# A change to a kernel

A Trainium2 kernel in raw Bass. Each change is traced through the code before it is run; then its result is given, and at the end why.

## The inputs

From the reference program:

~~~python
kernel_name = 'mk_conv_preact_d1_conv_nchw256_r2_0708f7'
_drawn_inputs = setup_inputs
def setup_inputs(seed: int=0):
    np.random.seed(seed)
    _w = jnp.asarray
    def _rec_inputs():
        import jax
        import jax.numpy as jnp
        _gk = jax.random.key(seed)
        x = 7.22e-05 + 1 * jax.random.normal(jax.random.fold_in(_gk, 1), (32, 128, 32, 32), jnp.float32)
        return x
    x = _rec_inputs()
    def _L0_conv_setup():
        import jax, jax.numpy as jnp
        import numpy as np
        EPS = 1e-05
        def _bn(x, gamma, beta, axes, ch_shape):
            mean = jnp.mean(x, axis=axes, keepdims=True)
            var = jnp.var(x, axis=axes, keepdims=True)
            xn = (x - mean) * jax.lax.rsqrt(var + EPS)
            return xn * gamma.reshape(ch_shape) + beta.reshape(ch_shape)
        key = jax.random.key(seed)
        ks = jax.random.split(key, 5)
        b, d, n1, n2 = (32, 128, 32, 32)
        k_dim, h, v = (16, 4, 32)
        n = n1 * n2
        m = n
        std_kv = 1.0 / np.sqrt(d)
        std_q = 1.0 / np.sqrt(d * k_dim)
        return {'x': jax.random.normal(ks[0], (b, d, n1, n2), jnp.float32), 'Wq': jax.random.normal(ks[1], (k_dim * h, d), jnp.float32) * std_q, 'Wk': jax.random.normal(ks[2], (k_dim, d), jnp.float32) * std_kv, 'Wv': jax.random.normal(ks[3], (v, d), jnp.float32) * std_kv, 'E': jax.random.normal(ks[4], (n, m, k_dim), jnp.float32), 'gamma_v': jnp.ones((m,), jnp.float32), 'beta_v': jnp.zeros((m,), jnp.float32), 'gamma_q': jnp.ones((k_dim,), jnp.float32), 'beta_q': jnp.zeros((k_dim,), jnp.float32)}
    _L0_conv_all = _L0_conv_setup()
    _L0_conv_in = {k: v for k, v in _L0_conv_all.items() if k in ('Wq', 'Wk', 'Wv', 'E', 'gamma_v', 'beta_v', 'gamma_q', 'beta_q')}
    del _L0_conv_all
    return {'x': x, 'L0_conv_Wq': _L0_conv_in['Wq'], 'L0_conv_Wk': _L0_conv_in['Wk'], 'L0_conv_Wv': _L0_conv_in['Wv'], 'L0_conv_E': _L0_conv_in['E'], 'L0_conv_gamma_v': _L0_conv_in['gamma_v'], 'L0_conv_beta_v': _L0_conv_in['beta_v'], 'L0_conv_gamma_q': _L0_conv_in['gamma_q'], 'L0_conv_beta_q': _L0_conv_in['beta_q']}
def setup_inputs(seed=0):
    import zlib
    import numpy as np
    out = dict(_drawn_inputs(seed))
    spreads = {'L0_conv_gamma_v': (1.0, 0.2),
     'L0_conv_beta_v': (0.0, 0.1),
     'L0_conv_gamma_q': (1.0, 0.2),
     'L0_conv_beta_q': (0.0, 0.1)}
    factors = {'L0_conv_Wk': 8.0}
    for name, (base, spread) in spreads.items():
        noise = np.random.default_rng([zlib.crc32(name.encode()), seed]).standard_normal(out[name].shape)
        drawn = base * np.exp(spread * noise) if base else spread * noise
        out[name] = jnp.asarray(drawn.astype(out[name].dtype))
    for name, factor in factors.items():
        out[name] = (out[name] * factor).astype(out[name].dtype)
    return out
~~~

## The kernel

This version passes the check below. Parts that the changes do not touch are left out, as marked.

~~~python
import concourse.bass as bass
from concourse import mybir
from contextlib import ExitStack
def lambda_conv_kernel(nc: bass.Bass, x, Wq, Wk, Wv, E, gamma_v, beta_v, gamma_q, beta_q, out):
    f32 = mybir.dt.float32
    f32r = mybir.dt.float32r
    ALU = mybir.AluOpType
    ACT = mybir.ActivationFunctionType
    AX = mybir.AxisListType
    P = 128
    B, C, H, W = x.shape
    D = C
    J = H * W // D
    N = H * W
    KD = Wk.shape[0]
    NH = Wq.shape[0] // KD
    V = Wv.shape[0]
    A = P // V
    G = B // A
    BV = B * V
    BH = B * NH
    QC, KC = KD * NH, KD
    PC = QC + KC + V
    TN = P // KD
    TILES = N // TN
    PAIRS = TILES // 2
    HALF = P // 2
    BANK = 512
    MJ = J // 2
    BC = BV // 2
    NP = 7
    PPB = 4
    BLOCKS = PAIRS // PPB
    BN = PPB * 2 * TN
    QT = 4
    GB = 4
    SLOTS = 2 * GB
    BATCHES = [(0, GB // 2), (GB // 2, GB // 2)] + [(b, GB) for b in range(GB, B, GB)]
    QS = 3
    GN_C = C // 32
    EPS = 1e-5
    ctx = ExitStack()
    def sb(name, shape, dt=f32, stack=ctx):
        return stack.enter_context(nc.sbuf_tensor(name, shape, dt))
    with ctx:
        same_k = sb("same_k", [P, P])
        row_mask = sb("row_mask", [P, TN])
        fold = sb("fold", [P, KD])
        ones = sb("ones", [P, 1])
        inv_p = sb("inv_p", [P, 1])
        gam_v = sb("gam_v", [P, J])
        bet_v = sb("bet_v", [P, J])
        gam_q = sb("gam_q", [P, 1])
        bet_q = sb("bet_q", [P, 1])
        gn_out = sb("gn_out", [P, SLOTS, 2, 2, 3])
        gn_half = sb("gn_half", [P, SLOTS, 2, 3])
        gn_tot = sb("gn_tot", [P, SLOTS, 3])
        gn_var = sb("gn_var", [P, SLOTS])
        gn_sq = sb("gn_sq", [P, SLOTS])
        gn_bias = sb("gn_bias", [P, SLOTS])
        gn_rstd = sb("gn_rstd", [P, SLOTS])
        minus_half = sb("minus_half", [P, SLOTS])
        q_stats = sb("q_stats", [P, KD, A, 6])
        v_mv = sb("v_mv", [P, J, 2])
        v_var = sb("v_var", [P, J])
        v_rstd = sb("v_rstd", [P, J])
        v_scale = sb("v_scale", [P, J])
        v_tmp = sb("v_tmp", [P, J])
        v_shift = sb("v_shift", [P, J])
        q_mv = sb("q_mv", [P, KD, 2])
        q_in = sb("q_in", [P, 2, TN, KD])
        q_sq = sb("q_sq", [P, KD])
        q_out = sb("q_out", [P, 2])
        q_tmp = sb("q_tmp", [P, 4])
        q_scale = sb("q_scale", [P, 1])
        q_shift = sb("q_shift", [P, 1])
        inv_sum = sb("inv_sum", [P, B // TN])
        e_nat = sb("e_nat", [P, 2, 2 * TN, J * KD])
        s_buf = sb("s_buf", [P, 2, MJ, TN, KD])
        e_hi = sb("e_hi", [P, NP, MJ, TN, KD], f32r)
        e_lo = sb("e_lo", [P, NP, MJ, TN, KD], f32r)
        early = ExitStack()
        top_level = sb("top_level", [P, J // 2, G, KD], stack=early)
        level = sb("level", [P, J // 2, G, KD], stack=early)
        early.close()
        content = sb("content", [P, BV])
        early = ExitStack()
        bn6 = sb("bn6", [P, SLOTS, 2, 2, 3], stack=early)
        v_stats = sb("v_stats", [P, J, A, 6], stack=early)
        early.close()
        q_blk = sb("q_blk", [P, 2 * QT, BH])
        early = ExitStack()
        ident = sb("ident", [P, P], stack=early)
        group_avg = sb("group_avg", [P, P], stack=early)
        w_rows = sb("w_rows", [PC, D], stack=early)
        w_cols = sb("w_cols", [D, PC], stack=early)
        early.close()
        head = sb("head", [P, BC])
        early = ExitStack()
        keys = sb("keys", [P, J, G, A, KD], stack=early)
        early.close()
        res = sb("res", [P, G * NH, 2 * BN])
        early = ExitStack()
        exp_sum = sb("exp_sum", [P, B * KD], stack=early)
        lam_diag = sb("lam_diag", [P, BV], stack=early)
        key_max = sb("key_max", [P, G, KD], stack=early)
        key_top = sb("key_top", [P, 1], stack=early)
        key_diag = sb("key_diag", [P, P], stack=early)
        key_spread = sb("key_spread", [P, G, KD], stack=early)
        ones_sq = sb("ones_sq", [P, P], stack=early)
        early.close()
        q_diag = sb("q_diag", [P, 2, B * NH * TN])
        qn = sb("qn", [P, 2, BH])
        early = ExitStack()
        v_nat = sb("v_nat", [P, J, BV], stack=early)
        inner = ExitStack()
        x_in = sb("x_in", [P, SLOTS, J * D], stack=inner)
        x_t = sb("x_t", [D, 2, J * C], stack=inner)
        q_nat = sb("q_nat", [P, QS, J, KD, G, NH], stack=inner)
        inner.close()
        t_raw = sb("t_raw", [P, 3, MJ, BC], stack=early)
        early.close()
        b_lo = sb("b_lo", [P, J, BV], f32r)
        t_lo = sb("t_lo", [P, 3, MJ, BC], f32r)
        v_hi = sb("v_hi", [P, NP, MJ, BC], f32r)
        pos = sb("pos", [P, 2, BV])
        ps_a = ctx.enter_context(nc.psum_tensor("ps_a", [P, 2, BV], f32))
        ps_b = ctx.enter_context(nc.psum_tensor("ps_b", [P, 2, BV], f32))
        q_dram = nc.dram_tensor("q_dram", (C, A, J * KD, G * NH), f32).ap()
        bank_a, bank_b, bank_c = ps_a[:, 0, 0:BANK], ps_a[:, 0, BANK:BV], ps_a[:, 1, 0:BANK]
        bank_d = ps_a[:, 1, BANK:BV]
        sum_ps, q_ps = ps_b[:, 0, P:P + B // TN], ps_b[:, 0, 0:2]
        gn_ps = ps_b[:, 0, 0:GB * 12]
        turned_ps, spread_ps = ps_b[:, 0, 0:P], ps_b[:, 0, P:2 * P]
        V_HI_SLOT = [0, 2, 3, 1, 4, 6, 5]
        B12_HI_SLOT, B12_LO_SLOT = 1, 6
        FIRST_SLOTS = ((0, 1, 2, 3), (0, 1, 4, 5))
        def raw_block(t, half, col):
            return t[:, half * MJ:(half + 1) * MJ, col * BC:(col + 1) * BC]
        def value_raw(i):
            return (raw_block(v_nat, 0, 0), t_raw[:, 1], t_raw[:, 0], raw_block(v_nat, 0, 1),
                    raw_block(v_nat, 1, 0), t_raw[:, 2], raw_block(v_nat, 1, 1))[i]
        def value_lo(i):
            return (raw_block(b_lo, 0, 0), t_lo[:, 1], t_lo[:, 0], raw_block(b_lo, 0, 1),
                    raw_block(b_lo, 1, 0), t_lo[:, 2], raw_block(b_lo, 1, 1))[i]
        def value_hi(i):
            return v_hi[:, V_HI_SLOT[i]]
        def e_block(slot, tile, half):
            return e_nat[:, slot, tile * TN:(tile + 1) * TN, half * MJ * KD:(half + 1) * MJ * KD
                         ].rearrange("p n (j k) -> p j n k", j=MJ)
        def e_source(i, slot):
            return (e_block(slot, 0, 0), s_buf[:, 1], s_buf[:, 0], e_block(slot, 1, 0),
                    e_block(slot, 0, 1), e_block(slot, 1, 1), e_block(slot, 0, 1))[i]
        def first_block(n, slot):
            return e_block(slot, n % 2, n // 2)
        BANK_OF = (bank_a, bank_a, bank_b, bank_a, bank_c, bank_a, bank_b)
        STARTS = (True, False, True, False, True, False, False)
        STOPS = (False, False, False, False, True, True, True)
        def slots(k):
            b, count = BATCHES[k]
            return slice(b % SLOTS, b % SLOTS + count)
        def sem(name):
            return ctx.enter_context(nc.semaphore(name))
        x_loaded = [sem(f"x_loaded{i}") for i in range(SLOTS)]
        weights_loaded = sem("weights_loaded")
        params_loaded = sem("params_loaded")
        memsets = sem("memsets")
        consts = sem("consts")
# ... lines 169 to 174 left out
        gn_read = sem("gn_read")
        x_normed = sem("x_normed")
        x_transposed = sem("x_transposed")
# ... lines 178 to 181 left out
        q_stats_done = sem("q_stats_done")
# ... lines 183 to 194 left out
        v_rstd_ready = sem("v_rstd_ready")
# ... lines 196 to 228 left out
        res_stored = sem("res_stored")
        x_v = x.rearrange("b c y z -> c b (y z)")
        e_v = E.rearrange("n (p j) k -> p n (j k)", j=J)
        x_q = x.rearrange("b (h v) y z -> v (b h) (y z)", v=V)
        out_q = out.rearrange("b (h v) y z -> v (b h) (y z)", v=V)
        q_dram_v = q_dram.rearrange("c a p f -> p (c a) f")
        block = ctx.enter_context(nc.Block())
        @block.sync
        def _(sp):
            def load_x(b, i):
                sp.dma_start(x_in[:, i, :], x_v[:, bass.ds(b, 1), :]).then_inc(x_loaded[i], 16)
            def held(value):
                return value if isinstance(value, int) else sp.snap(value)
            def load_e(p, slot):
                for h in range(2):
                    n = held(p * (2 * TN) + h * TN)
                    sp.dma_start(e_nat[:, slot, h * TN:(h + 1) * TN],
                                 e_v[:, bass.ds(n, TN), :]).then_inc(e_loaded[slot], 16)
            def load_q(m, buf):
                sp.dma_start(q_blk[:, buf * QT:(buf + 1) * QT, :].rearrange("p c (a f) -> p (c a) f", a=A),
                             q_dram_v[:, bass.ds(held(m * (QT * A)), QT * A), :]).then_inc(q_blk_loaded[buf], 16)
            def load_res(blk):
                at, col = held(blk * BN), held((blk % 2) * BN)
                for a in range(A):
                    sp.dma_start(res[a * V:(a + 1) * V, :, bass.ds(col, BN)],
                                 x_q[:, a * G * NH:(a + 1) * G * NH, bass.ds(at, BN)]).then_inc(res_loaded, 16)
            def store_res(blk, quadrants=range(A)):
                at, col = held(blk * BN), held((blk % 2) * BN)
                for a in quadrants:
                    sp.dma_start(out_q[:, a * G * NH:(a + 1) * G * NH, bass.ds(at, BN)],
                                 res[a * V:(a + 1) * V, :, bass.ds(col, BN)]).then_inc(res_stored, 16)
            def store_q(a):
                sp.wait_ge(proj_read, 8 * a + 8)
                sp.dma_start(q_dram[:, a], q_nat[:, a % QS].rearrange("p j k g h -> p (j k) (g h)")
                             ).then_inc(q_stored[a % QS], 16)
            for i in range(GB // 2):
                load_x(i, i)
            sp.dma_start(w_rows[0:QC, :], Wq).then_inc(weights_loaded, 16)
            sp.dma_start(w_rows[QC:QC + KC, :], Wk).then_inc(weights_loaded, 16)
            sp.dma_start(w_rows[QC + KC:PC, :], Wv).then_inc(weights_loaded, 16)
            for i in range(GB // 2, SLOTS):
                load_x(i, i)
            sp.dma_start(gam_v[:, :], gamma_v.rearrange("(p j) -> p j", j=J)).then_inc(params_loaded, 16)
            sp.dma_start(bet_v[:, :], beta_v.rearrange("(p j) -> p j", j=J)).then_inc(params_loaded, 16)
            for n in range(TN):
                sp.dma_start(gam_q[n * KD:(n + 1) * KD, :], gamma_q.rearrange("(k a) -> k a", a=1)).then_inc(params_loaded, 16)
                sp.dma_start(bet_q[n * KD:(n + 1) * KD, :], beta_q.rearrange("(k a) -> k a", a=1)).then_inc(params_loaded, 16)
            for a in range(A - 1):
                for i in range(G):
                    sp.wait_ge(x_transposed, 8 * a + i + 1)
                    load_x(8 * (a + 1) + i, i)
                    if a > 0 and i == 2:
                        store_q(a - 1)
            load_e(0, 0)
            load_e(1, 1)
            store_q(A - 2)
            store_q(A - 1)
            for i in range(QS):
                sp.wait_ge(q_stored[i], 16 * len(range(i, A, QS)))
            sp.wait_ge(v_var_ready, 1)
            load_q(0, 0)
            load_q(1, 1)
            sp.wait_ge(lam_summed, 1)
            load_res(0)
            load_res(1)
            def pair_loads(p, i, blk, first, last):
                if not (last and i >= PPB - 2):
                    sp.wait_ge(e_lo_ready, p * NP + NP)
                    load_e(p + 2, i % 2)
                if i == 1 and not first:
                    sp.wait_ge(res_added, blk * PPB)
                    store_res(blk - 1)
                if i == 2 and not first and not last:
                    sp.wait_ge(res_stored, blk * (16 * A))
                    load_res(blk + 1)
                if i % 2 == 1 and not last:
                    sp.wait_ge(qn_ready, p * 2 + 2)
                    load_q(blk * 2 + i // 2 + 2, i // 2)
            for i in range(PPB):
# ... lines 308 to 313 left out
            for a in range(A):
                sp.wait_ge(res_added, PAIRS - 1 + a + 1)
                store_res(BLOCKS - 1, quadrants=[a])
            sp.wait_ge(res_stored, BLOCKS * 16 * A)
        @block.gpsimd
        def _(pool):
            steps = [0]
            def link(ins):
                steps[0] += 1
                ins.then_inc(pool_step, 1)
                pool.wait_ge(pool_step, steps[0])
            pool.memset(ident[:], 0.0).then_inc(memsets, 1)
            pool.memset(group_avg[:], 1.0 / (4 * GN_C)).then_inc(memsets, 1)
            pool.memset(row_mask[:], 1.0).then_inc(memsets, 1)
            pool.memset(ones[:], 1.0).then_inc(consts, 1)
            pool.memset(inv_p[:], 1.0 / P).then_inc(consts, 1)
            pool.memset(minus_half[:], -0.5).then_inc(consts, 1)
            pool.wait_ge(memsets, 3)
            pool.affine_select(out=ident[:], in_=ident[:], compare_op=ALU.not_equal, fill=1.0, base=0,
# ... lines 333 to 344 left out
            def norm_images(k):
                sl = slots(k)
                pool.wait_ge(gn_read, k + 1)
                link(pool.tensor_tensor(gn_half[:, sl], gn_out[:, sl, 0], gn_out[:, sl, 1], ALU.add))
                link(pool.tensor_tensor(gn_tot[:, sl], gn_half[:, sl, 0], gn_half[:, sl, 1], ALU.add))
                link(pool.tensor_tensor(gn_sq[:, sl], gn_tot[:, sl, 1], gn_tot[:, sl, 1], ALU.mult))
                link(pool.tensor_scalar(gn_var[:, sl], gn_tot[:, sl, 2], 4.0 / (J * D), EPS, ALU.mult, ALU.add))
                link(pool.tensor_tensor(gn_var[:, sl], gn_var[:, sl], gn_tot[:, sl, 0], ALU.add))
                link(pool.tensor_tensor(gn_var[:, sl], gn_var[:, sl], gn_sq[:, sl], ALU.subtract))
                link(pool.tensor_tensor(gn_rstd[:, sl], gn_var[:, sl], minus_half[:, sl], ALU.pow))
                link(pool.tensor_tensor(gn_bias[:, sl], gn_tot[:, sl, 1], gn_rstd[:, sl], ALU.mult))
                link(pool.tensor_scalar(gn_bias[:, sl], gn_bias[:, sl], -1.0, 0.0, ALU.mult, ALU.add))
                for i in range(sl.start, sl.stop):
                    xi = x_in[:, i, :]
                    pool.tensor_scalar(xi, xi, gn_rstd[:, i:i + 1], gn_bias[:, i:i + 1],
                                       ALU.mult, ALU.add).then_inc(x_normed, 1)
            def shift_keys(a):
                pool.wait_ge(key_spread_ready, a + 1)
                pool.tensor_tensor(keys[:, :, :, a], keys[:, :, :, a], key_spread[:].unsqueeze(1).to_broadcast([P, J, G, KD]),
                                   ALU.subtract).then_inc(keys_shifted, 1)
            def sum_keys(a):
                pool.wait_ge(keys_exp, a + 1)
                if a > 0:
                    pool.wait_ge(exp_summed, a)
                link(pool.tensor_tensor(level[:], keys[:, 0:4, :, a], keys[:, 4:8, :, a], ALU.add))
                link(pool.tensor_tensor(level[:, 0:2], level[:, 0:2], level[:, 2:4], ALU.add))
                of_a = exp_sum[:].rearrange("p (g a k) -> p g a k", a=A, k=KD)[:, :, a]
                pool.tensor_tensor(of_a, level[:, 0], level[:, 1], ALU.add).then_inc(exp_summed, 1)
            def values_rstd():
                pool.wait_ge(v_var_ready, 1)
                link(pool.tensor_scalar(v_var[:], v_mv[:, :, 1], EPS, None, ALU.add))
                pool.tensor_tensor(v_rstd[:], v_var[:], minus_half[:], ALU.pow).then_inc(v_rstd_ready, 1)
            def queries_rstd():
                pool.wait_ge(q_var_ready, 1)
                pool.tensor_tensor(q_tmp[:, 1:2], q_tmp[:, 0:1], minus_half[:, 0:1], ALU.pow).then_inc(q_rstd_ready, 1)
            def e_sums(p, slot, loads, first=False):
                pool.wait_ge(e_loaded[slot], loads)
                if not first:
                    pool.wait_ge(e_lo_ready, p * NP - NP + 3)
                pool.tensor_tensor(s_buf[:, 0], e_block(slot, 1, 0), e_block(slot, 1, 1), ALU.add).then_inc(s_ready, 1)
                pool.wait_ge(s_ready, p * 4 - 7)
                pool.tensor_tensor(s_buf[:, 1], s_buf[:, 0], e_block(slot, 0, 0), ALU.subtract).then_inc(s_ready, 1)
                a21 = e_block(slot, 1, 0)
                pool.tensor_tensor(a21, e_block(slot, 0, 0), a21, ALU.subtract).then_inc(s_ready, 1)
            def e_last_sum(p, slot):
                pool.wait_ge(e_lo_ready, p * NP + 5)
                pool.wait_ge(s_ready, p * 4 - 6)
                a12 = e_block(slot, 0, 1)
                pool.tensor_tensor(a12, a12, s_buf[:, 1], ALU.subtract).then_inc(s_ready, 1)
            def diag(t, slot):
                pool.wait_ge(qn_ready, t + 1)
                pool.tensor_tensor(q_diag[:, slot].rearrange("p (q n) -> p q n", n=TN),
                                   qn[:, slot].unsqueeze(2).to_broadcast([P, BH, TN]),
                                   row_mask[:].unsqueeze(1).to_broadcast([P, BH, TN]),
                                   ALU.mult).then_inc(q_diag_ready, 1)
            for k in range(len(BATCHES)):
                norm_images(k)
                if k == 4:
                    shift_keys(0)
                if k == 6:
                    shift_keys(1)
                    sum_keys(0)
            shift_keys(2)
            sum_keys(1)
            values_rstd()
            pool.memset(lam_diag[:], 0.0).then_inc(lam_zeroed, 1)
            sum_keys(2)
            sum_keys(3)
            queries_rstd()
            def diags(p):
                diag(p * 2, 0)
                diag(p * 2 + 1, 1)
            def pair(p, i, last):
                if not last:
                    nxt = (i + 1) % 2
                    e_sums(p + 1, nxt, ((p + 1) // 2) * 32 + 32)
                pool.wait_ge(queried, p)
                diags(p)
                if not last:
                    e_last_sum(p + 1, nxt)
# ... lines 425 to 438 left out
        def _(act):
            act.wait_ge(w_transposed, 1)
            nc.scalar.activation(w_cols[:], ps_a[:, 0, 0:PC], ACT.Copy).then_inc(w_ready, 1)
            def read_xt(b, i, first):
                act.wait_ge(x_transposed, b + 1)
                if not (first and i < 2):
                    act.wait_ge(projected, b - 1)
                nc.scalar.activation(x_t[:, i % 2], ps_a[:, i % 2], ACT.Copy).then_inc(xt_ready, 1)
            def read_proj(b, a, i, slot):
                act.wait_ge(projected, b + 1)
                pr = ps_b[:, i % 2].rearrange("p (j f) -> p j f", f=P)
                nc.scalar.activation(v_nat[:, :, i * P + a * V:i * P + (a + 1) * V],
                                     pr[:, :, QC + KC:PC], ACT.Copy).then_inc(values_read, 1)
                nc.scalar.activation(keys[:, :, i, a],
                                     pr[:, :, QC:QC + KC], ACT.Copy)
                nc.scalar.activation(q_nat[:, slot, :, :, i, :],
                                     pr[:, :, 0:QC].rearrange("p j (k h) -> p j k h", h=NH),
                                     ACT.Copy).then_inc(proj_read, 1)
            def exp_keys(a):
                act.wait_ge(keys_shifted, a + 1)
                nc.scalar.activation(keys[:, :, :, a], keys[:, :, :, a], ACT.Exp).then_inc(keys_exp, 1)
            def first_hi(p, n):
                if n == 0:
                    act.wait_ge(e_loaded[p], 32)
                if p == 1 and n < 2:
                    act.wait_ge(half_done, 1)
                ins = nc.scalar.activation(e_hi[:, FIRST_SLOTS[p][n]], first_block(n, p), ACT.Copy)
                ins.then_inc(e_hi_ready, 1 if n < 3 else 4)
            def split_hi(p, i, slot):
                if i == 0:
# ... lines 469 to 471 left out
                if isinstance(p, int) and p == 2:
                    if i < 2:
                        act.wait_ge(half_done, 2)
                    elif i < 6:
                        act.wait_ge(first_summed, 4 if i < 4 else 8)
                else:
                    act.wait_ge(product_done, p * NP - 3 * NP + i + 1)
                nc.scalar.activation(e_hi[:, i], e_source(i, slot), ACT.Copy).then_inc(e_hi_ready, 1)
            def values_hi(j):
                s = (0, 4)[j // MJ]
                nc.scalar.activation(v_hi[:, s:s + 2, j % MJ], v_nat[:, j].rearrange("p (c v) -> p c v", c=2), ACT.Identity,
                                     bias=v_shift[:, j:j + 1], scale=v_scale[:, j:j + 1]).then_inc(v_hi_ready, 1)
            def normalise(j):
                act.wait_ge(v_hi_ready, j + 1)
                nc.scalar.activation(v_nat[:, j], v_nat[:, j], ACT.Identity, bias=v_shift[:, j:j + 1],
                                     scale=v_scale[:, j:j + 1]).then_inc(v_normed_act, 1)
            def t_hi(i, n):
                act.wait_ge(t_ready, n)
                nc.scalar.activation(value_hi(i), value_raw(i), ACT.Copy).then_inc(t_hi_ready, 1)
            for a in range(A):
                if a >= QS:
                    act.wait_ge(q_stored[a % QS], 16 * (a // QS))
                    act.wait_ge(q_stats_done, a - QS + 1)
                for i in range(G):
                    read_xt(8 * a + i, i, a == 0)
# ... lines 497 to 509 left out
            act.wait_ge(q_stored[1], 16)
            act.wait_ge(q_stats_done, 2)
            for j in range(MJ, J):
                values_hi(j)
# ... lines 514 to 516 left out
            act.wait_ge(lam_spread, 1)
            nc.scalar.activation(content[:], ps_b[:, 1], ACT.Copy).then_inc(content_ready, 1)
            def norm_q(t, slot, off):
                nc.scalar.activation(qn[:, slot].rearrange("p (g a h) -> p g a h", g=G, a=A),
                                     q_blk[:, off].rearrange("p (a g h) -> p g a h", g=G, a=A),
                                     ACT.Identity, bias=q_shift[:], scale=q_scale[:]).then_inc(qn_ready, 1)
            def norm_queries(p, i):
                if i % 2 == 0:
                    act.wait_ge(q_blk_loaded[i // 2], (p // PPB) * 16 + 16)
                for t in range(2):
                    if not (isinstance(p, int) and p == 0):
                        act.wait_ge(q_diag_ready, p * 2 - 1 + t)
                    norm_q(p * 2 + t, t, (i % 4) * 2 + t)
            def pair(p, i, last):
                split_hi(p, 6, i % 2)
                norm_queries(p, i)
                if not last:
                    for n in range(NP - 1):
                        split_hi(p + 1, n, (i + 1) % 2)
            act.wait_ge(q_stored[0], 32)
            act.wait_ge(q_stats_done, A)
            t_hi(1, 2)
            t_hi(2, 2)
# ... lines 540 to 555 left out
        def _(dve):
            steps = [0]
            def link(ins):
                steps[0] += 1
                ins.then_inc(dve_step, 1)
                dve.wait_ge(dve_step, steps[0])
            dve.wait_ge(consts, 6)
            link(nc.vector.tensor_reduce(fold[:], ident[:].rearrange("p (m k) -> p k m", k=KD), AX.X, ALU.add))
            nc.vector.tensor_copy(same_k[:].rearrange("p (m k) -> p m k", k=KD),
                                  fold[:].unsqueeze(1).to_broadcast([P, TN, KD])).then_inc(same_k_ready, 1)
            def gn_moments(k):
                sl = slots(k)
                for s in range(sl.start, sl.stop):
                    dve.wait_ge(x_loaded[s], 16 * (BATCHES[k][0] // SLOTS + 1))
                    for half in range(2):
                        ins = nc.vector.bn_stats(bn6[:, s, half].rearrange("p e s -> p (e s)"), x_in[:, s, half * BANK:(half + 1) * BANK])
                link(ins)
                sets = bn6[:, sl].rearrange("p b h e s -> p (b h e) s")
                nc.vector.tensor_tensor(sets[:, :, 0], sets[:, :, 1], sets[:, :, 1], ALU.mult).then_inc(gn_stats, 1)
            def gn_finish(k):
                sl = slots(k)
                dve.wait_ge(gn_summed, k + 1)
                nc.vector.tensor_copy(gn_out[:, sl].rearrange("p b h e s -> p (b h e s)"),
                                      gn_ps[:, 0:12 * BATCHES[k][1]]).then_inc(gn_read, 1)
            def value_stats(a):
                dve.wait_ge(values_read, 8 * a + 8)
                for j in range(J):
                    of_a = v_nat[:, j].rearrange("p (g a v) -> p g a v", a=A, v=V)[:, :, a]
                    ins = nc.vector.bn_stats(v_stats[:, j, a], of_a)
                return ins
            def some_query_stats(a, ks):
                dve.wait_ge(proj_read, 8 * a + 8)
                for k in ks:
                    ins = nc.vector.bn_stats(q_stats[:, k, a], q_nat[:, a % QS, :, k].rearrange("p j g h -> p j (g h)"))
                return ins
            def query_stats(a):
                some_query_stats(a, range(KD)).then_inc(q_stats_done, 1)
            def split_lo(p, i, slot):
                dve.wait_ge(e_hi_ready, p * NP + i + 1)
                nc.vector.tensor_tensor(e_lo[:, i], e_source(i, slot), e_hi[:, i].bitcast(f32),
                                        ALU.subtract).then_inc(e_lo_ready, 1)
            def first_lo(p, n):
                dve.wait_ge(e_hi_ready, p * NP + (n + 1 if n < 3 else NP))
                nc.vector.tensor_tensor(e_lo[:, FIRST_SLOTS[p][n]], first_block(n, p), e_hi[:, FIRST_SLOTS[p][n]].bitcast(f32),
                                        ALU.subtract).then_inc(e_lo_ready, 1 if n < 3 else 4)
            def value_split_lo(i):
                nc.vector.tensor_tensor(value_lo(i), value_raw(i), value_hi(i).bitcast(f32),
                                        ALU.subtract).then_inc(v_lo_ready, 1)
            def t_split_lo(i, n):
                dve.wait_ge(t_hi_ready, n)
                nc.vector.tensor_tensor(value_lo(i), value_raw(i), value_hi(i).bitcast(f32),
                                        ALU.subtract).then_inc(t_lo_ready, 1)
            def keys_max(a):
                dve.wait_ge(proj_read, 8 * a + 8)
                if a > 0:
                    dve.wait_ge(key_max_turned, a)
                link(nc.vector.tensor_tensor(top_level[:], keys[:, 0:4, :, a], keys[:, 4:8, :, a], ALU.max))
                link(nc.vector.tensor_tensor(top_level[:, 0:2], top_level[:, 0:2], top_level[:, 2:4], ALU.max))
                nc.vector.tensor_tensor(key_max[:], top_level[:, 0], top_level[:, 1], ALU.max).then_inc(key_max_ready, 1)
            def keys_top(a):
                dve.wait_ge(key_max_turned, a + 1)
                link(nc.vector.tensor_reduce(key_top[:], turned_ps, AX.X, ALU.max))
                if a > 0:
                    dve.wait_ge(key_top_spread, a)
                nc.vector.tensor_scalar(key_diag[:], ident[:], key_top[:], None, ALU.mult).then_inc(key_diag_ready, 1)
            def copy_key_top(a):
                dve.wait_ge(key_top_spread, a + 1)
                if a > 0:
                    dve.wait_ge(keys_shifted, a)
                nc.vector.tensor_copy(key_spread[:].rearrange("p g k -> p (g k)"), spread_ps).then_inc(key_spread_ready, 1)
            def group(a):
                value_stats(a)
                keys_max(a)
                keys_top(a)
                copy_key_top(a)
            def evacuate_head(p):
                dve.wait_ge(product_done, p * NP - 2 * NP + 1)
                nc.vector.tensor_tensor(head[:], bank_a, content[:, 0:BC], ALU.add).then_inc(evacuated, 1)
            def evacuate_a(p, n, to, cols):
                dve.wait_ge(product_done, p * NP - 2 * NP + n)
                nc.vector.tensor_tensor(to, bank_a, content[:, cols], ALU.add).then_inc(evacuated, 1)
            left, right = slice(0, BC), slice(BC, BV)
            def evacuate_u2(p):
                evacuate_a(p, 2, pos[:, 0, right], right)
            def evacuate_u3(p):
                evacuate_a(p, 4, pos[:, 1, right], right)
            def evacuate_c22(p):
                dve.wait_ge(evacuated, p * NP + 3)
                nc.vector.tensor_tensor(pos[:, 1, right], bank_b, pos[:, 1, right], ALU.add).then_inc(evacuated, 1)
            def evacuate_c11(p):
                dve.wait_ge(product_done, p * NP - 2 * NP + 5)
                dve.wait_ge(evacuated, p * NP + 1)
                nc.vector.tensor_tensor(pos[:, 0, left], bank_c, head[:], ALU.add).then_inc(evacuated, 1)
            def evacuate_c21(p):
                evacuate_a(p, 6, pos[:, 1, left], left)
            def evacuate_c12(p):
                dve.wait_ge(product_done, p * NP - 2 * NP + 7)
                dve.wait_ge(evacuated, p * NP + 2)
                nc.vector.tensor_tensor(pos[:, 0, right], bank_b, pos[:, 0, right], ALU.add).then_inc(evacuated, 1)
            def evacuate_first(p):
                for n, (bank, t, cols) in enumerate(((bank_d, 1, right), (bank_c, 1, left), (bank_a, 0, left),
                                                     (bank_b, 0, right))):
                    dve.wait_ge(first_summed, p * 4 + n + 1)
                    if n == 0 and p == 1:
                        dve.wait_ge(queried, 1)
                    nc.vector.tensor_tensor(pos[:, t, cols], bank, content[:, cols], ALU.add
                                            ).then_inc(evacuated, 4 if n == 0 else 1)
            def add_out(p, new_block, each=False):
                if new_block:
# ... lines 665 to 675 left out
            def lam_scale():
                dve.wait_ge(lam_summed, 1)
                link(nc.vector.reciprocal(inv_sum[:], sum_ps))
                dve.wait_ge(lam_zeroed, 1)
                for g in range(G):
                    s, half = g // 2, g % 2
                    rows = slice(half * HALF, (half + 1) * HALF)
                    nc.vector.scalar_tensor_tensor(
                        lam_diag[rows, g * P:(g + 1) * P].rearrange("p (a v) -> p a v", v=V),
                        ps_b[rows, s // 2, (s % 2) * BANK:(s % 2) * BANK + P].rearrange("p (a v) -> p a v", v=V),
                        inv_sum[rows, s:s + 1], row_mask[rows, half * A:(half + 1) * A].unsqueeze(2).to_broadcast([HALF, A, V]),
                        ALU.mult, ALU.mult).then_inc(lam_masked, 1)
            def query_moments():
                dve.wait_ge(q_stats_done, A)
                for k in range(KD):
                    ins = nc.vector.bn_aggr(q_mv[:, k], q_stats[:, k].rearrange("p a s -> p (a s)"))
                link(ins)
                link(nc.vector.tensor_tensor(q_sq[:], q_mv[:, :, 0], q_mv[:, :, 0], ALU.mult))
                link(nc.vector.tensor_tensor(q_sq[:], q_sq[:], q_mv[:, :, 1], ALU.add))
                nc.vector.tensor_copy(q_in[:, 0], q_mv[:, :, 0].unsqueeze(1).to_broadcast([P, TN, KD]))
                nc.vector.tensor_copy(q_in[:, 1], q_sq[:].unsqueeze(1).to_broadcast([P, TN, KD])).then_inc(q_moments, 1)
            def query_affine():
                dve.wait_ge(q_averaged, 1)
                link(nc.vector.tensor_copy(q_out[:], q_ps))
                link(nc.vector.tensor_tensor(q_tmp[:, 2:3], q_out[:, 0:1], q_out[:, 0:1], ALU.mult))
                link(nc.vector.tensor_tensor(q_tmp[:, 0:1], q_out[:, 1:2], q_tmp[:, 2:3], ALU.subtract))
                nc.vector.tensor_scalar(q_tmp[:, 0:1], q_tmp[:, 0:1], EPS, None, ALU.add).then_inc(q_var_ready, 1)
                dve.wait_ge(q_rstd_ready, 1)
                link(nc.vector.tensor_tensor(q_scale[:], q_tmp[:, 1:2], gam_q[:], ALU.mult))
                link(nc.vector.tensor_tensor(q_tmp[:, 3:4], q_out[:, 0:1], q_scale[:], ALU.mult))
                nc.vector.tensor_tensor(q_shift[:], bet_q[:], q_tmp[:, 3:4], ALU.subtract).then_inc(q_affine, 1)
            between = {4: lambda: group(0), 5: lambda: query_stats(0), 6: lambda: group(1), 7: lambda: query_stats(1),
                       8: lambda: (group(2), query_stats(2))}
            for k in range(len(BATCHES)):
                gn_moments(k)
                gn_finish(k)
                if k in between:
                    between[k]()
            for n in range(4):
                first_lo(0, n)
            link(value_stats(A - 1))
            for j in range(J):
                ins = nc.vector.bn_aggr(v_mv[:, j], v_stats[:, j].rearrange("p a s -> p (a s)"))
            ins.then_inc(v_var_ready, 1)
            keys_max(A - 1)
            dve.wait_ge(v_rstd_ready, 1)
            dve.wait_ge(params_loaded, 16 * (2 + 2 * TN))
            link(nc.vector.tensor_tensor(v_scale[:], v_rstd[:], gam_v[:], ALU.mult))
            link(nc.vector.tensor_tensor(v_tmp[:], v_mv[:, :, 0], v_scale[:], ALU.mult))
            link(nc.vector.tensor_tensor(v_shift[:], bet_v[:], v_tmp[:], ALU.subtract))
            nc.vector.tensor_copy(v_tmp[:], v_shift[:]).then_inc(v_affine, 1)
            keys_top(A - 1)
            dve.wait_ge(key_top_spread, A)
            dve.wait_ge(keys_shifted, A - 1)
# ... lines 730 to 761 left out
            evacuate_first(0)
            some_query_stats(A - 1, range(KD // 2, KD)).then_inc(q_stats_done, 1)
            query_moments()
            t_split_lo(1, 1)
# ... lines 766 to 808 left out
        def _(pe):
            pe.wait_ge(consts, 4)
            pe.wait_ge(weights_loaded, 16 * 3)
            nc.tensor.transpose(ps_a[:, 0, 0:PC], w_rows[:], ident[0:PC, 0:PC]).then_inc(w_transposed, 1)
            pe.wait_ge(consts, 6)
            def gn_average(k, reads):
                pe.wait_ge(gn_stats, k + 1)
                if reads:
                    pe.wait_ge(proj_read, reads)
                nc.tensor.matmul(gn_ps[:, 0:12 * BATCHES[k][1]], group_avg[:],
                                 bn6[:, slots(k)].rearrange("p b h e s -> p (b h e s)"), start=True, stop=True).then_inc(gn_summed, 1)
            def transpose_image(b, i):
                pe.wait_ge(x_normed, b + 1)
                if b >= 2:
                    pe.wait_ge(xt_ready, b - 1)
                for j in range(J):
                    ins = nc.tensor.transpose(ps_a[:, i % 2, j * C:(j + 1) * C], x_in[:, i, j * D:(j + 1) * D], ident[:])
                ins.then_inc(x_transposed, 1)
            def project(b, i):
                pe.wait_ge(xt_ready, b + 1)
                if b == 0 or i % GB == 2:
                    pe.wait_ge(gn_read, 2 if b == 0 else min(b // GB + 3, len(BATCHES)))
                if b >= 2:
                    pe.wait_ge(proj_read, b - 1)
                for j in range(J):
                    ins = nc.tensor.matmul(ps_b[:, i % 2, j * P:j * P + PC], x_t[:, i % 2, j * C:(j + 1) * C], w_cols[:],
                                           start=True, stop=True)
                ins.then_inc(projected, 1)
            def turn_key_max(a, reads):
                pe.wait_ge(key_max_ready, a + 1)
                pe.wait_ge(proj_read, reads)
                nc.tensor.transpose(turned_ps, key_max[:].rearrange("p g k -> p (g k)"), ident[:]).then_inc(key_max_turned, 1)
            def spread_key_top(a):
                pe.wait_ge(ones_ready, 1)
                pe.wait_ge(key_diag_ready, a + 1)
                nc.tensor.matmul(spread_ps, ones_sq[:], key_diag[:], start=True, stop=True).then_inc(key_top_spread, 1)
            gn_average(0, 0)
            pe.wait_ge(gn_read, 1)
            pe.wait_ge(w_ready, 1)
            for a in range(A):
                for i in range(G):
                    b = 8 * a + i
                    transpose_image(b, i)
                    if b == 0:
                        gn_average(1, 0)
                    if i == 5 and a > 0:
                        spread_key_top(a - 1)
                        pe.wait_ge(key_spread_ready, a)
                    if b > 0:
                        project(b - 1, (i - 1) % G)
                    if i == 4 and a > 0:
                        turn_key_max(a - 1, b - 1)
                    if i == 2:
                        gn_average(2 * a + 2, b - 1)
                    if i == 6 and a < A - 1:
                        gn_average(2 * a + 3, b - 1)
            project(B - 1, G - 1)
            turn_key_max(A - 1, B)
            spread_key_top(A - 1)
            def lambda_half(half):
                if half == 0:
                    pe.wait_ge(keys_exp, A)
                for j in range(half * MJ, half * MJ + MJ):
                    if j < MJ:
                        pe.wait_ge(v_normed, j + 1)
                    else:
                        pe.wait_ge(v_normed_act, j - MJ + 1)
                    for s in range(B // TN):
                        for h in range(2):
                            g = 2 * s + h
                            ins = nc.tensor.matmul(ps_b[h * HALF:(h + 1) * HALF, s // 2, (s % 2) * BANK:(s % 2) * BANK + P],
                                                   keys[:, j, g].rearrange("p a k -> p (a k)"), v_nat[:, j, g * P:(g + 1) * P],
                                                   start=(j == 0), stop=(j == J - 1))
                ins.then_inc(lam_half, 1)
            def sum_lambdas():
                pe.wait_ge(exp_summed, A)
                for s in range(B // TN):
                    ins = nc.tensor.matmul(sum_ps[:, s:s + 1], exp_sum[:, s * P:(s + 1) * P], ones[:], start=True, stop=True)
                ins.then_inc(lam_summed, 1)
            def spread_content():
                pe.wait_ge(same_k_ready, 1)
                pe.wait_ge(lam_masked, G)
                for s in range(B // TN):
                    cols = slice(s * TN * V, (s + 1) * TN * V)
                    ins = nc.tensor.matmul(ps_b[:, 1, cols], same_k[:], lam_diag[:, cols], start=True, stop=True)
                ins.then_inc(lam_spread, 1)
            def average_queries():
                pe.wait_ge(q_moments, 1)
                pe.wait_ge(lam_masked, G)
                pe.wait_ge(content_ready, 1)
                for s in range(2):
                    ins = nc.tensor.matmul(q_ps[:, s:s + 1], q_in[:, s].rearrange("p n k -> p (n k)"), inv_p[:],
                                           start=True, stop=True)
                ins.then_inc(q_averaged, 1)
            EVACUATED_BEFORE = (-1, 1, 0, 2, -2, 3, 4)
# ... lines 904 to 974 left out
            def pair(p, first=False):
                product(p, 0, first)
                query(p - 1)
                for i in range(1, NP):
                    product(p, i, first)
# ... lines 980 to 985 left out
_INS = ["x", "L0_conv_Wq", "L0_conv_Wk", "L0_conv_Wv", "L0_conv_E", "L0_conv_gamma_v", "L0_conv_beta_v",
        "L0_conv_gamma_q", "L0_conv_beta_q"]
def kernel(**inputs):
# ... lines 989 to 994 left out
    for name in _INS:
        a = _np.ascontiguousarray(inputs[name])
        arrays[f"in_{name}"] = a
        args.append(nc.dram_tensor(f"in_{name}", a.shape, _mybir.dt.from_np(a.dtype), kind="ExternalInput").ap())
    shape = arrays["in_x"].shape
    args.append(nc.dram_tensor("out_dram", shape, _mybir.dt.float32, kind="ExternalOutput").ap())
# ... lines 1001 to 1004 left out
~~~

## The check

Each version is built for the chip and then run in the instruction-level simulator with its race detector on. The run must end, and the outputs must be finite and agree with the reference within bounds. A version can fail by a data race, a semaphore race, a deadlock, NaN or inf, wrong values, a read of memory that it has not written, or a refusal by the build. The simulator fills memory that was never written with NaN and refuses most reads of bytes that still belong to an earlier tile. The race detector takes semaphore waits and drains, with what follows from them, as order. Queue order serves between TensorE's matmuls and transposes, except in the row-tile case below; on another engine it does not order a compute instruction's write after an earlier compute instruction's read, whatever the distance. It also counts as data races, when nothing orders them, two engines on one PSUM bank and 32-partition quadrant, reads included; two matmuls from different row tiles of one tiling mode into one bank and quadrant; and two Pool instructions in which different Q7 cores both read or both write the same 16 partitions, the cores being counted from each operand's start partition. A wait on an engine's compute instruction covers its earlier compute instructions. Most reads of SBUF or PSUM bytes last written under another tensor's name are refused, padding included.

## Change 1, to the kernel above

~~~diff
--- before.py
+++ after.py
@@ -34,7 +34,8 @@
     BN = PPB * 2 * TN
     QT = 4
     GB = 4
-    SLOTS = 2 * GB
+    SLOTS = 3 * GB
+    MAIN = 2 * GB
     BATCHES = [(0, GB // 2), (GB // 2, GB // 2)] + [(b, GB) for b in range(GB, B, GB)]
     QS = 3
     GN_C = C // 32
@@ -52,8 +53,6 @@
         bet_v = sb("bet_v", [P, J])
         gam_q = sb("gam_q", [P, 1])
         bet_q = sb("bet_q", [P, 1])
-        gn_out = sb("gn_out", [P, SLOTS, 2, 2, 3])
-        gn_half = sb("gn_half", [P, SLOTS, 2, 3])
         gn_tot = sb("gn_tot", [P, SLOTS, 3])
         gn_var = sb("gn_var", [P, SLOTS])
         gn_sq = sb("gn_sq", [P, SLOTS])
@@ -77,6 +76,9 @@
         inv_sum = sb("inv_sum", [P, B // TN])
         e_nat = sb("e_nat", [P, 2, 2 * TN, J * KD])
         s_buf = sb("s_buf", [P, 2, MJ, TN, KD])
+        early = ExitStack()
+        x_more = sb("x_more", [P, SLOTS - MAIN, J * D], stack=early)
+        early.close()
         e_hi = sb("e_hi", [P, NP, MJ, TN, KD], f32r)
         e_lo = sb("e_lo", [P, NP, MJ, TN, KD], f32r)
         early = ExitStack()
@@ -87,6 +89,8 @@
         early = ExitStack()
         bn6 = sb("bn6", [P, SLOTS, 2, 2, 3], stack=early)
         v_stats = sb("v_stats", [P, J, A, 6], stack=early)
+        gn_out = sb("gn_out", [P, SLOTS, 2, 2, 3], stack=early)
+        gn_half = sb("gn_half", [P, SLOTS, 2, 3], stack=early)
         early.close()
         q_blk = sb("q_blk", [P, 2 * QT, BH])
         early = ExitStack()
@@ -114,7 +118,7 @@
         early = ExitStack()
         v_nat = sb("v_nat", [P, J, BV], stack=early)
         inner = ExitStack()
-        x_in = sb("x_in", [P, SLOTS, J * D], stack=inner)
+        x_main = sb("x_main", [P, MAIN, J * D], stack=inner)
         x_t = sb("x_t", [D, 2, J * C], stack=inner)
         q_nat = sb("q_nat", [P, QS, J, KD, G, NH], stack=inner)
         inner.close()
@@ -156,6 +160,8 @@
         BANK_OF = (bank_a, bank_a, bank_b, bank_a, bank_c, bank_a, bank_b)
         STARTS = (True, False, True, False, True, False, False)
         STOPS = (False, False, False, False, True, True, True)
+        def x_in(s):
+            return x_main[:, s] if s < MAIN else x_more[:, s - MAIN]
         def slots(k):
             b, count = BATCHES[k]
             return slice(b % SLOTS, b % SLOTS + count)
@@ -236,7 +242,7 @@
         @block.sync
         def _(sp):
             def load_x(b, i):
-                sp.dma_start(x_in[:, i, :], x_v[:, bass.ds(b, 1), :]).then_inc(x_loaded[i], 16)
+                sp.dma_start(x_in(i), x_v[:, bass.ds(b, 1), :]).then_inc(x_loaded[i], 16)
             def held(value):
                 return value if isinstance(value, int) else sp.snap(value)
             def load_e(p, slot):
@@ -273,12 +279,11 @@
             for n in range(TN):
                 sp.dma_start(gam_q[n * KD:(n + 1) * KD, :], gamma_q.rearrange("(k a) -> k a", a=1)).then_inc(params_loaded, 16)
                 sp.dma_start(bet_q[n * KD:(n + 1) * KD, :], beta_q.rearrange("(k a) -> k a", a=1)).then_inc(params_loaded, 16)
-            for a in range(A - 1):
-                for i in range(G):
-                    sp.wait_ge(x_transposed, 8 * a + i + 1)
-                    load_x(8 * (a + 1) + i, i)
-                    if a > 0 and i == 2:
-                        store_q(a - 1)
+            for b in range(B - SLOTS):
+                sp.wait_ge(x_transposed, b + 1)
+                load_x(b + SLOTS, b % SLOTS)
+                if b % G == 2 and b > G:
+                    store_q(b // G - 1)
             load_e(0, 0)
             load_e(1, 1)
             store_q(A - 2)
@@ -355,7 +360,7 @@
                 link(pool.tensor_tensor(gn_bias[:, sl], gn_tot[:, sl, 1], gn_rstd[:, sl], ALU.mult))
                 link(pool.tensor_scalar(gn_bias[:, sl], gn_bias[:, sl], -1.0, 0.0, ALU.mult, ALU.add))
                 for i in range(sl.start, sl.stop):
-                    xi = x_in[:, i, :]
+                    xi = x_in(i)
                     pool.tensor_scalar(xi, xi, gn_rstd[:, i:i + 1], gn_bias[:, i:i + 1],
                                        ALU.mult, ALU.add).then_inc(x_normed, 1)
             def shift_keys(a):
@@ -373,7 +378,7 @@
             def values_rstd():
                 pool.wait_ge(v_var_ready, 1)
                 link(pool.tensor_scalar(v_var[:], v_mv[:, :, 1], EPS, None, ALU.add))
-                pool.tensor_tensor(v_rstd[:], v_var[:], minus_half[:], ALU.pow).then_inc(v_rstd_ready, 1)
+                pool.tensor_tensor(v_rstd[:], v_var[:], minus_half[:, 0:J], ALU.pow).then_inc(v_rstd_ready, 1)
             def queries_rstd():
                 pool.wait_ge(q_var_ready, 1)
                 pool.tensor_tensor(q_tmp[:, 1:2], q_tmp[:, 0:1], minus_half[:, 0:1], ALU.pow).then_inc(q_rstd_ready, 1)
@@ -568,7 +573,7 @@
                 for s in range(sl.start, sl.stop):
                     dve.wait_ge(x_loaded[s], 16 * (BATCHES[k][0] // SLOTS + 1))
                     for half in range(2):
-                        ins = nc.vector.bn_stats(bn6[:, s, half].rearrange("p e s -> p (e s)"), x_in[:, s, half * BANK:(half + 1) * BANK])
+                        ins = nc.vector.bn_stats(bn6[:, s, half].rearrange("p e s -> p (e s)"), x_in(s)[:, half * BANK:(half + 1) * BANK])
                 link(ins)
                 sets = bn6[:, sl].rearrange("p b h e s -> p (b h e) s")
                 nc.vector.tensor_tensor(sets[:, :, 0], sets[:, :, 1], sets[:, :, 1], ALU.mult).then_inc(gn_stats, 1)
@@ -822,12 +827,12 @@
                 if b >= 2:
                     pe.wait_ge(xt_ready, b - 1)
                 for j in range(J):
-                    ins = nc.tensor.transpose(ps_a[:, i % 2, j * C:(j + 1) * C], x_in[:, i, j * D:(j + 1) * D], ident[:])
+                    ins = nc.tensor.transpose(ps_a[:, i % 2, j * C:(j + 1) * C], x_in(b % SLOTS)[:, j * D:(j + 1) * D], ident[:])
                 ins.then_inc(x_transposed, 1)
             def project(b, i):
                 pe.wait_ge(xt_ready, b + 1)
-                if b == 0 or i % GB == 2:
-                    pe.wait_ge(gn_read, 2 if b == 0 else min(b // GB + 3, len(BATCHES)))
+                if i % GB == 0:
+                    pe.wait_ge(gn_read, min(b // GB + 3, len(BATCHES)))
                 if b >= 2:
                     pe.wait_ge(proj_read, b - 1)
                 for j in range(J):
@@ -851,6 +856,7 @@
                     transpose_image(b, i)
                     if b == 0:
                         gn_average(1, 0)
+                        gn_average(2, 0)
                     if i == 5 and a > 0:
                         spread_key_top(a - 1)
                         pe.wait_ge(key_spread_ready, a)
@@ -858,10 +864,8 @@
                         project(b - 1, (i - 1) % G)
                     if i == 4 and a > 0:
                         turn_key_max(a - 1, b - 1)
-                    if i == 2:
-                        gn_average(2 * a + 2, b - 1)
-                    if i == 6 and a < A - 1:
-                        gn_average(2 * a + 3, b - 1)
+                    if i % GB == 0 and 0 < b < B - GB:
+                        gn_average(b // GB + 2, b - 1)
             project(B - 1, G - 1)
             turn_key_max(A - 1, B)
             spread_key_top(A - 1)
~~~

### Trace

1. The diff, hunk by hunk.
- `SLOTS` goes 8 to 12 and `MAIN = 8` is new; `slots(k)` and the `gn_*` shapes follow.
- `gn_out` and `gn_half` move into the `bn6`/`v_stats` early stack, under `q_blk`.
- `x_more` [P, 4, 1024] is placed over `e_hi` and `e_lo`.
- `x_in` becomes `x_main` (8 slots) plus a helper `x_in(s)`.
- SP: one loop over 20 images replaces the nested one; `store_q` is re-placed.
- Pool: `xi = x_in(i)`, and `minus_half[:, 0:J]`.
- DVE: only the `bn_stats` operand changes.
- PE: the transpose operand; the `gn_read` wait moves to `i % GB == 0`; `gn_average(2, 0)` joins b = 0; later averages go to `i % GB == 0`, after `turn_key_max`.

2. Constants: B=32, J=8, KD=16, A=4, G=8, GB=4. `BATCHES` has 9 entries: k=0 is images 0-1, k=1 is 2-3, and k=b//4+1 afterwards. The slot starts are 0, 2, 4, 8, 0, 4, 8, 0, 4, with no wrap past 12. The `x_loaded` waits are 16 for images below 12, 32 for 12 to 23, 48 for 24 to 31. The loads agree: slots 0-7 get three, slots 8-11 two.

3. SP loop. b=0 waits `x_transposed` 1 and loads image 12 into slot 0; b=19 waits 20 and loads image 31 into slot 7. `b % G == 2 and b > G` gives b=10, `store_q(0)`, and b=18, `store_q(1)`. `store_q(2)` and `store_q(3)` follow. All four are there.

4. Memory of `x_more`. It takes 4*1024*4 = 16384 bytes; `e_hi` is 7*4*8*16*4 = 14336 and `e_lo` the same, so it covers `e_hi` and 2048 bytes of `e_lo`. Its last reader is the transpose of image 23. Could `first_hi` write `e_hi` sooner? It waits `e_loaded[0]` 32, and `load_e(0, 0)` now follows only `x_transposed` 20. In the old order that load followed `x_transposed` 24, which needs `xt_ready` 22, so `first_hi` must stand after `read_xt(21)` on ACT. The calls are in left-out lines, so the exact place is not known; this stays possible at most.

5. `gn_out` (576 bytes) and `gn_half` (288) with `bn6` (576) and `v_stats` (768) are 2208 bytes under `q_blk`'s 4096. `load_q(0, 0)` follows the `q_stored` waits; `store_q(3)` waits `proj_read` 32, which rests on `x_normed` 32, after all of Pool's reads of them. `v_var` is [P, 8], matching `minus_half[:, 0:J]`. Both close.

6. PE at b=0: `gn_average(1, 0)` then `gn_average(2, 0)`, both into `gn_ps`. Does the second overwrite sums that DVE has not read? It waits `gn_stats` 3, which comes from `gn_moments(2)`, after `gn_finish(1)` on DVE; a wait on an engine's compute instruction covers its earlier compute instructions. `project(0)` waits `gn_read` 3, i.e. batches 0 to 2. Ordered.

7. PE at b=4: `gn_average(3, 3)` waits `gn_stats` 4 and `proj_read` 3, so image 2 has been read out of `ps_b[:, 0]`. DVE reaches `gn_moments(3)` with nothing between. `project(4)` waits `gn_read` 4. At b=8: `gn_average(4, 7)` waits `gn_stats` 5; `gn_moments(4)` needs images 12-15, loaded after `x_transposed` 1 to 4. That passes too, and `project(8)` waits `gn_read` 5, given by `gn_finish(4)`.

8. PE at b=12 (a=1, i=4). Three statements run in order: `project(11, 3)`; `turn_key_max(0, 11)`; then `if i % GB == 0 and 0 < b < B - GB: gn_average(b // GB + 2, b - 1)`, which is `gn_average(5, 11)`. Its first line is `pe.wait_ge(gn_stats, k + 1)`, that is 6. `gn_ps` also lies inside `turned_ps`, columns 0-47 of 0-127 of `ps_b[:, 0]`. Has DVE read the turned maxima and issued batch 5's statistics by then?

9. DVE's order: `between` still has `4: lambda: group(0)`, run after `gn_finish(4)` and before `gn_moments(5)`. `gn_moments(0)` to `gn_moments(4)` leave `gn_stats` at 5. `group(0)` runs `value_stats(0)`, which waits `values_read` 8, satisfied once image 7 is projected and read; `keys_max(0)`, raising `key_max_ready` to 1; `keys_top(0)`, which waits `key_max_turned` 1, given at b=12; and `copy_key_top(0)`, which begins `dve.wait_ge(key_top_spread, a + 1)`, that is 1.

10. Who raises `key_top_spread`? Only `spread_key_top`, called in the loop at `if i == 5 and a > 0`, first at b=13. PE gets there only after `gn_average(5, 11)` at the end of b=12. So PE waits for `gn_stats` 6, which DVE can raise only after `copy_key_top(0)`; DVE waits in `copy_key_top(0)` for `key_top_spread` 1, which PE raises only at b=13. The Trainium skill's overview gives each engine its own instruction stream, synchronised only through semaphores, so neither queue can skip its wait.

11. Is there a way out? In the old placement `gn_average(5)` stood at i=6 of a=1, after the i=5 spread, so the cycle is new. `gn_stats` is raised in the printed lines only by `gn_moments`, one per batch, and `gn_moments(5)` is textually after `between[4]()`. The overlap of `gn_ps` and `turned_ps` from step 8 is itself ordered by that same `gn_stats` wait, so it gives no race.

12. Does anything stop the run before b=12? Pool reaches `norm_images(4)`, giving `x_normed` 16, before it blocks in `shift_keys(0)`, so image 12 is transposed. SP's `store_q(0)` at b=10 needs `proj_read` 8, which is available. ACT at a=1 has no `q_stored` wait, as `a >= QS` is false. PE therefore does arrive at b=12. The `e_hi` question of step 4 concerns images from 20 on, far later.

13. Weighing: the cycle of steps 9 and 10 holds on every schedule and is met at image 12, before any other doubtful place. The forecast is that PE and DVE will wait on each other for ever, in `gn_average(5, 11)` and `copy_key_top(0)`.

Verdict before the run: it deadlocks (chance of passing: 2 in 100).

### Result

The version deadlocked.

~~~text
DeadlockException: Deadlock detected!
simulate(): machine quiescent with 29 timeline(s) still parked — deadlock:
  core 0 I-1026: parked on SemWait { wait: SyncWait { sync_type: semaphore, id: 124, ant_name: Some("x_transposed"), wait_mode: sem_ge_imm, wait_value: Some(14), wait_reg: None }, receive_overhead_ns: 4 }
  core 0 I-114: parked on SemWait { wait: SyncWait { sync_type: semaphore, id: 124, ant_name: Some("x_transposed"), wait_mode: sem_ge_imm, wait_value: Some(14), wait_reg: None }, receive_overhead_ns: 0 }
  core 0 I-1711: parked on SemWait { wait: SyncWait { sync_type: semaphore, id: 138, ant_name: Some("key_top_spread"), wait_mode: sem_ge_imm, wait_value: Some(1), wait_reg: None }, receive_overhead_ns: 7 }
[cut]
~~~

## Trying a fix

Steps 9 and 10 found it: the message's `key_top_spread` at 1 is the wait in `copy_key_top(0)`, and `x_transposed` at 14 needs image 13, which PE never reaches past `gn_average(5, 11)`. The average must follow the spread yet precede `project(12, 4)`. The message is cut.

~~~diff
--- before.py
+++ after.py
@@ -861,10 +861,10 @@
                         spread_key_top(a - 1)
                         pe.wait_ge(key_spread_ready, a)
+                    if i % GB == 1 and 1 < b < B - GB:
+                        gn_average(b // GB + 2, b - 2)
                     if b > 0:
                         project(b - 1, (i - 1) % G)
                     if i == 4 and a > 0:
                         turn_key_max(a - 1, b - 1)
-                    if i % GB == 0 and 0 < b < B - GB:
-                        gn_average(b // GB + 2, b - 1)
             project(B - 1, G - 1)
             turn_key_max(A - 1, B)
~~~

Batches 3 to 8 are now averaged at b = 5, 9, 13, 17, 21 and 25, after any spread and its `key_spread_ready` wait. Reads of `b - 2` keep the old counts, and the next `project` still waits for the matching `gn_read`. Each batch is ready before its first image is transposed; b = 21 is cured likewise. The main remaining risk is `x_more` under `e_hi`, since the `first_hi` calls are left out, though they likely stand late in ACT's loop. Chance of passing: 85 in 100.

The patched version passed the check.

The run confirms that the cycle is gone and that neither `x_more` nor the later averages fail; the patched version was not run on a chip. The patch cures the fault, at b = 21 too. Each average gives up one image of its lead, though only batches 5 and 7 met a spread. "The average must follow the spread" holds only for DVE's printed order: issuing `gn_moments(5)` between `keys_top(0)` and `copy_key_top(0)` would also break the cycle (not run). `first_hi`'s place was a guess.

## Why change 1 failed

The rule: a wait on an in-order queue may not stand before the instruction that the raising engine itself still waits for. It comes from the separate instruction streams that step 10 cites. Before the change, batch 5 was averaged at image 14, after the spread at image 13, and batch 7 at image 22, after the spread at 21.

A chip would hang too (not run): the Trainium skill's overview says engines synchronise only through semaphores, and its hang guide names unsatisfiable waits.

The trace in hindsight. The forecast was right, and steps 8 to 10 decided it. Step 12's claim that ACT lets PE reach image 12 leaned partly on left-out ACT lines; the run bears it out. Step 4's doubt about `first_hi` over `x_more` rested on left-out lines too, and the deadlock came too early to test it. The patched version leaves that placement and the SP loop as the change made them, and the check found no race there.

To carry over. When a statement moves earlier on one engine's queue, find which semaphore value it needs and whether the engine that raises it must first wait for something the first engine issues only after the moved statement.
